# A change to a kernel

A Trainium2 kernel in raw Bass for eight cores. Each change is traced through the code before it is run; then its result is given, and at the end why.

## The inputs

From the reference program:

~~~python
kernel_name = 'mk_seq_preln_d1_jaxref_1024_af4056'
def setup_inputs(seed: int = 0):
    np.random.seed(seed)
    _w = jnp.asarray
    def _L0_attn_setup():
        import jax, jax.numpy as jnp
        import numpy as np
        import math
        HIDDEN = 1024
        HEADS = 16
        HEAD = HIDDEN // HEADS
        B, N = (2, 2048)
        NEG_INF = -10000.0
        key = jax.random.key(seed)
        k1, k2, k3, k4, k5 = jax.random.split(key, 5)
        s = 1.0 / math.sqrt(HIDDEN)
        return {'encodings': jax.random.normal(k1, (B, N, HIDDEN), dtype=jnp.float32), 'attn_w': jax.random.uniform(k2, (3 * HIDDEN, HIDDEN), minval=-s, maxval=s, dtype=jnp.float32), 'attn_b': jax.random.uniform(k3, (3 * HIDDEN,), minval=-s, maxval=s, dtype=jnp.float32), 'out_w': jax.random.uniform(k4, (HIDDEN, HIDDEN), minval=-s, maxval=s, dtype=jnp.float32), 'out_b': jax.random.uniform(k5, (HIDDEN,), minval=-s, maxval=s, dtype=jnp.float32)}
    _L0_attn_in = _L0_attn_setup()
    def _L0_ffn_setup():
        import jax, jax.numpy as jnp
        import numpy as np
        D_MODEL = 1024
        M = 64
        INNER = 16
        key = jax.random.key(seed)
        ks = jax.random.split(key, 9)
        def init(k, shape, fan_in):
            bound = 1.0 / np.sqrt(fan_in)
            return jax.random.uniform(k, shape, jnp.float32, -bound, bound)
        x = jax.random.normal(ks[0], (16, 4096, D_MODEL), dtype=jnp.float32)
        Win = init(ks[1], (D_MODEL, M), D_MODEL)
        bin_ = init(ks[2], (M,), D_MODEL)
        W1 = init(ks[3], (M, INNER), 1)
        b1 = init(ks[4], (M, INNER), 1)
        W2 = init(ks[5], (M, INNER), INNER)
        b2 = init(ks[6], (M,), INNER)
        Wout = init(ks[7], (M, D_MODEL), M)
        bout = init(ks[8], (D_MODEL,), M)
        return {'x': x, 'Win': Win, 'bin_': bin_, 'W1': W1, 'b1': b1, 'W2': W2, 'b2': b2, 'Wout': Wout, 'bout': bout}
    _L0_ffn_in = _L0_ffn_setup()
    _d = {
        "L0_attn_encodings": _L0_attn_in["encodings"],
        "L0_attn_attn_w": _L0_attn_in["attn_w"],
        "L0_attn_attn_b": _L0_attn_in["attn_b"],
        "L0_attn_out_w": _L0_attn_in["out_w"],
        "L0_attn_out_b": _L0_attn_in["out_b"],
        "L0_ffn_Win": _L0_ffn_in["Win"],
        "L0_ffn_bin_": _L0_ffn_in["bin_"],
        "L0_ffn_W1": _L0_ffn_in["W1"],
        "L0_ffn_b1": _L0_ffn_in["b1"],
        "L0_ffn_W2": _L0_ffn_in["W2"],
        "L0_ffn_b2": _L0_ffn_in["b2"],
        "L0_ffn_Wout": _L0_ffn_in["Wout"],
        "L0_ffn_bout": _L0_ffn_in["bout"],
    }
    _x0 = _d["L0_attn_encodings"]
    _d["L0_attn_encodings"] = jax.random.normal(jax.random.fold_in(jax.random.key(seed), 1), (32, 2048, 1024), dtype=_x0.dtype)
    del _x0
    return _d
~~~

## The kernel

This version passes the check below. Parts that the changes do not touch are left out, as marked.

~~~python
import numpy as np
import ml_dtypes
import concourse.bass as bass
import concourse.mybir as mybir
from concourse.bass_utils import run_bass_kernel_spmd
from contextlib import ExitStack
from collections import namedtuple
F32 = mybir.dt.float32
BF16 = mybir.dt.bfloat16
AF = mybir.ActivationFunctionType
ALU = mybir.AluOpType
NSEQ = 4
T = 2048
D = 1024
NH = 16
NP = 8
NG = 4
QB = 512
Step = namedtuple("Step", "kind i a b half")
PSF_KINDS = ("QK", "V", "T1", "T2", "CT", "OP", "SC", "FC", "WO", "BR")
def rounds_of(i):
    nkt = 4 * (i % NG + 1)
    return [(i, u, k0, k0 == 0, k0 + 2 == nkt) for u in range(NP) for k0 in range(0, nkt, 2)]
def tokens(i, nst):
    epi, nx = i - 1, i + 1
    has_n, has_e = nx < nst, 0 <= epi < nst
    C, H = [], []
    def chain(kind, st, a=0, b=0, need=0, side=()):
        C.append((kind, st, a, b, need, list(side)))
    def short(kind, st, a, b, need, side=()):
        H.append((kind, st, a, b, need, list(side)))
    def ls1(t):
        return [("LS", nx, 0, t)] if has_n else []
    def xb(t):
        return [("XB", epi, t, 0)] if has_e else []
    if i == 0:
# ... lines 37 to 44 left out
        lead = len(C)
        C[lead - 8][5].extend(ls1(0) + ls1(1) + [("LR", nx, 0, 0)])
        C[lead - 7][5].extend([("LN", nx, 0, 0)])
        for r in range(2):
            chain("BR", 0, r, 0)
    elif i < nst:
        extra = [ls1(0), ls1(1) + ([("LR", nx, 0, 0)] if has_n else []),
                 xb(0) + ([("LN", nx, 0, 0)] if has_n else []), xb(1)]
        for t in range(4):
            chain("V", i, t, 1, side=extra[t])
        chain("QK", i, 7, 0, side=xb(2))
        chain("QK", i, 7, 1, side=xb(3))
        lead = len(C)
    else:
        lead = 0
    op0 = len(C)
    if has_e:
        for t in range(4):
            for r in range(2):
                chain("OP", epi, t, r)
            C[-1][5].append(("LS", epi, 1, t))
        C[op0 + 3][5].append(("LR", epi, 1, 0))
        C[op0 + 4][5].append(("LN", epi, 1, 0))
        C[op0 + 7][5].append(("LR", epi, 1, 1))
    if has_n:
        for t in range(4):
            for h in range(2):
                side = []
                if h == 1:
                    if t < 2:
                        side.append(("LX", nx, t + 2, 0))
                    elif nx + 1 < nst:
                        side.append(("LX", nx + 1, t - 2, 0))
                    if t == 0:
                        side += [("LN", nx, 0, 1), ("LS", nx, 0, 2)]
                    elif t == 1:
                        side += [("LS", nx, 0, 3), ("LR", nx, 0, 1), ("LN", nx, 0, 2)]
                    elif t == 2:
                        side += [("LN", nx, 0, 3)]
                short("T1", nx, t, h, lead + (2 * t if has_e else 0), side)
    nt1 = len(H)
    if has_n:
        for u in range(3):
            for k in range(2):
                chain("QK", nx, u, k, need=nt1)
    if has_e:
        for t in range(4):
            for h in range(2):
                side = [("LN", epi, 1, t + 1)] if h == 1 and t < 3 else []
                short("T2", epi, t, h, op0 + (6, 7, 9, 10)[t] if has_n else op0 + 8, side)
        chain("SC", epi, need=len(H), side=[("RE", epi, j, 0) for j in range(0 if has_n else 8)])
    v0 = len(C)
    if has_n:
        for t in range(4):
            chain("V", nx, t, 0, need=nt1,
                  side=[("RE", epi, 2 * t + j, 0) for j in range(2)] if has_e else [])
    if has_e:
        chain("FC", epi)
        for t in range(4):
            for r in range(2):
                short("WO", epi, t, r, len(C) + (t if has_n else 0))
    if has_n:
        for u in range(3, 7):
            for k in range(2):
                chain("QK", nx, u, k, need=nt1)
    return C, H
SHORT_NS = {"T1": 240, "T2": 240, "CT": 240, "WO": 216}
CHAIN_NS = 1730
def plan(nst):
    out = []
    def add(kind, i, a=0, b=0, half=-1):
        out.append(Step(kind, i, a, b, half))
    def put(tok, which=None):
        kind, st, a, b, _, side = tok
        if which is None:
            add(kind, st, a, b, 2)
        else:
            add(kind, st, a, b, which)
        if which in (None, 1):
            for k in side:
                add(*k)
    for t in range(4):
        add("LX", 0, t)
    for t in range(4):
# ... lines 129 to 131 left out
        if t == 1:
            add("LN", 0, 0, 0)
    for t in range(4):
        for h in range(2):
            add("T1", 0, t, h, 2)
        if t < 3:
            add("LN", 0, 0, t + 1)
        if t < 2:
            add("LX", 1, t)
    for k in range(2):
        add("QK", 0, 0, k, 2)
    for t in range(4):
        add("V", 0, t, 0, 2)
# ... lines 145 to 147 left out
    for i in range(nst + 1):
        C, H = tokens(i, nst)
        total = len(C) * CHAIN_NS
        rs = rounds_of(i) if i < nst else []
        if i >= 1:
            for t in range(4):
                add("LXR", i - 1, t)
            for t in range(4 if i == nst else 0):
                add("XB", i - 1, t)
        nc_, nh, halfway, spent = 0, 0, False, 0.0
        wts = [1.0 + (0.5 if r[3] else 0.0) for r in rs]
        acc = 0.0
        pend = None
        def take_short():
            nonlocal nh
            if nh < len(H) and H[nh][4] <= nc_:
                put(H[nh])
                nh += 1
                return True
            return False
        def take_half():
            nonlocal nc_, halfway, spent
            if nc_ >= len(C) or C[nc_][4] > nh:
                return False
            put(C[nc_], 1 if halfway else 0)
            spent += CHAIN_NS / 2
            if halfway:
                nc_ += 1
            halfway = not halfway
            return True
        for m, (_, u, k0, first, last) in enumerate(rs):
# ... lines 179 to 182 left out
            if first and (i > 0 or u > 0):
                add("CT", *((i, u - 1) if u else (i - 1, 7)), 0, 2)
            else:
                take_short()
            if first and spent < acc * total - CHAIN_NS / 4:
                take_half()
            add("A", i, n)
            while spent < acc * total - CHAIN_NS / 4:
                if not take_half() and not take_short():
                    break
            n += 1
        if i == nst:
            add("CT", i - 1, 7, 0, 2)
        while nc_ < len(C) or nh < len(H):
            if not take_short():
                assert take_half(), (i, nc_, nh)
        assert not halfway
    return out
class Waiter:
    def __init__(self, engine):
        self.engine = engine
        self.seen = {}
    def wait_ge(self, sem, value):
        if value > self.seen.get(sem.num, 0):
            self.engine.wait_ge(sem, value)
            self.seen[sem.num] = value
def build_program(nseq=NSEQ):
    nc = bass.Bass(target_bir_lowering=False, dynamic_dma_scratch_size=8192)
    def din(name, shape, dt=F32):
        return nc.dram_tensor(name, shape, dt, kind="ExternalInput").ap()
    x_h = din("x", [nseq, T, D])
    out_h = nc.dram_tensor("out", [nseq, T, D], F32, kind="ExternalOutput").ap()
# ... lines 215 to 227 left out
    ident_h = din("ident", [128, 128], BF16)
    tril_h = din("tril", [128, 128], BF16)
    nst = nseq * NG
    steps = plan(nst)
    rounds = [r for i in range(nst) for r in rounds_of(i)]
    with ExitStack() as st:
        def sb(name, shape, dt):
            return st.enter_context(nc.sbuf_tensor(name, shape, dt))
# ... lines 236 to 242 left out
        s_v = sb("s_v", [128, 16 * NH * 65], BF16)
        s_q = sb("s_q", [128, NP * QB], BF16)
        s_xlnT = sb("s_xlnT", [128, 8 * QB], BF16)
        s_ct = [sb(f"s_ct{i}", [128, 8 * QB], BF16) for i in range(2)]
# ... lines 247 to 249 left out
        s_xln = [sb(f"s_xln{i}", [128, 1024], BF16) for i in range(2)]
        s_combn = sb("s_combn", [128, 512], BF16)
# ... lines 252 to 254 left out
        s_id = sb("s_id", [128, 128], BF16)
# ... lines 256 to 263 left out
        s_mv = [sb(f"s_mv{i}", [128, 8], F32) for i in range(2)]
        s_rs = [sb(f"s_rs{i}", [128, 4], F32) for i in range(2)]
        s_rc = sb("s_rc", [128, 8], F32)
        psS = st.enter_context(nc.psum_tensor("psS", [128, 2048], F32))
        psO = st.enter_context(nc.psum_tensor("psO", [128, 1024], F32))
        psF = [st.enter_context(nc.psum_tensor(f"psF{i}", [128, 512], F32)) for i in range(2)]
# ... lines 270 to 283 left out
        def masked_kts(i, k0):
            return [kt for kt in (k0, k0 + 1) if kt >= 4 * (i % NG)]
# ... lines 286 to 289 left out
        def on_act(s):
            return s.kind in ("QK", "V") and s.i % NG in (1, 2) and s.i > 0
        def sem(name):
            return st.enter_context(nc.semaphore(name))
        full = [sem(f"psF{f}_full") for f in range(2)]
        free = [sem(f"psF{f}_free") for f in range(2)]
        scored, expd, masked = sem("scored"), sem("expd"), sem("masked")
        attended, recipd, normed = sem("attended"), sem("recipd"), sem("normed")
# ... lines 298 to 301 left out
        xlnd = [sem(f"xln{k}") for k in range(2)]
        relud, biased = sem("relud"), sem("biased")
        consts, init = sem("consts_in"), sem("init_done")
# ... lines 305 to 312 left out
        def tok0(i):
            return divmod(i, NG)[0], divmod(i, NG)[1] * QB
        def half_cols(buf, h, t):
            return buf[:, 4 * h * QB:4 * (h + 1) * QB].rearrange("p (c t) -> p c t", c=4)[
                :, :, t * 128:(t + 1) * 128]
        def psum_ready(w, key):
            w.wait_ge(full[bank[key]], nth[key] + 1)
        def out_of_psum(w, key):
            w.wait_ge(free[bank[key]], nth[key] + 1)
        def x_source(i, t):
            return (s_xr[t], ld_xr[t], 16) if i == 0 and t >= 2 else (
                s_xl[t % 2], ld_xl[t % 2], 16 * (1 if i == 0 else 2 * i + t // 2))
        def sync(e):
            w = Waiter(e)
            for s in steps:
                i, t = s.i, s.a
                if s.kind == "LX":
                    dst, arrived, _ = x_source(i, t)
                    if i == 1 and t < 2:
                        w.wait_ge(xlnd[0], 2 * t + 2)
                    elif i >= 1:
                        w.wait_ge(xlnd[0], 8 * i + 2 * t - 2 if t >= 2 else 8 * i - 8 + 2 * t + 6)
                    sq, o = tok0(i)
                    e.dma_start(dst[:, :], x_h[sq, o + t * 128:o + (t + 1) * 128, :]).then_inc(arrived, 16)
                elif s.kind == "LXR":
                    if i == 0:
# ... lines 339 to 341 left out
                        else:
                            w.wait_ge(xlnd[0], 2 * t + 2)
# ... lines 344 to 347 left out
                elif s.kind == "WO" and s.b == 1:
# ... lines 349 to 352 left out
            for t in range(4):
                w.wait_ge(stored[t], 16 * nst)
        def tensor(e):
            w = Waiter(e)
            def chain(s, f, lhs, rhs, rows=128):
                for c in range(0 if s.half != 1 else 4, 8 if s.half != 0 else 4):
                    mm = e.matmul(psF[f][0:rows, :], lhs(c), rhs(c), start=c == 0, stop=c == 7,
                                  skip_group_check=True)
                    if c == 7:
                        mm.then_inc(full[f], 1)
            def transposes(f, buf, h):
                pf = psF[f][:, :].bitcast(BF16)
                for c in range(4):
                    cc = 4 * h + c
                    mm = e.transpose(pf[:, c * 128:(c + 1) * 128], buf[:, cc * 128:(cc + 1) * 128], s_id[:, :])
                mm.then_inc(full[f], 1)
            w.wait_ge(consts, 16 * 7)
            for s in steps:
# ... lines 371 to 393 left out
                elif s.kind == "A":
# ... lines 395 to 404 left out
                    for j in range(2):
# ... lines 406 to 412 left out
                        P = s_probs[(a % 2) * 2 + j]
                        for hi in range(2):
                            hh = 2 * u + hi
                            for t in range(m, 4):
                                mm = e.matmul(psO[:, hi * 512 + t * 65:hi * 512 + (t + 1) * 65],
# ... lines 418 to 420 left out
                                              stop=last and j == 1 and t == 3, skip_group_check=True)
                    mm.then_inc(attended, 1)
                elif s.kind == "QK":
                    if i == 0 and s.half != 1:
                        w.wait_ge(ld_wqk[a], 16)
                    for t in range(4):
                        for h in range(2):
                            out_of_psum(w, ("T1", i, t, h))
# ... lines 429 to 431 left out
                elif s.kind == "V":
                    if i == 0 and s.half != 1:
                        w.wait_ge(ld_wv[b], 16)
                    for h in range(2):
                        out_of_psum(w, ("T1", i, a, h))
                    chain(s, f, lambda c: s_xlnT[:, c * QB + a * 128:c * QB + (a + 1) * 128],
                          lambda c: s_wv[:, b * 4096 + c * 512:b * 4096 + (c + 1) * 512])
                elif s.kind == "T1" or s.kind == "T2":
                    k = 0 if s.kind == "T1" else 1
                    w.wait_ge(xlnd[k], 8 * i + 2 * a + b + 1)
                    transposes(f, s_xln[k], b)
                elif s.kind == "CT":
                    w.wait_ge(normed, 2 * (i * NP + a + 1))
                    transposes(f, s_combn, 0)
                elif s.kind == "OP":
                    for u in range(NP):
                        out_of_psum(w, ("CT", i, u, 0))
# ... lines 449 to 451 left out
                elif s.kind == "SC":
                    for t in range(4):
                        for h in range(2):
                            out_of_psum(w, ("T2", i, t, h))
# ... lines 456 to 479 left out
        def evacuate(e, w, s):
            i, a, b = s.i, s.a, s.b
            key = s[:4]
            f = bank[key]
            act = on_act(s)
            if s.kind == "QK":
                dst = (s_k[:, a * T + (i % NG) * QB:a * T + (i % NG + 1) * QB] if b
                       else s_q[:, a * QB:(a + 1) * QB])
                bias = s_bqk[:, a + 8 * b:a + 8 * b + 1]
                w.wait_ge(consts, 16 * 7)
                psum_ready(w, key)
                if act:
                    e.activation(dst, psF[f][:, :], AF.Identity, bias=bias).then_inc(free[f], 1)
                else:
                    e.tensor_scalar(dst, psF[f][:, :], bias, None, ALU.add).then_inc(free[f], 1)
                return
            if s.kind == "V":
                tt = (i % NG) * 4 + a
                dst = s_v[:, (tt * NH + 8 * b) * 65:(tt * NH + 8 * b + 8) * 65].rearrange(
                    "p (h l) -> p h l", l=65)[:, :, 0:64]
                src = psF[f][:, :].rearrange("p (h l) -> p h l", l=64)
            else:
                src = psF[f][:, :].bitcast(BF16)[:, 0:512]
                if s.kind == "CT":
                    dst = s_ct[i % 2][:, a * QB:(a + 1) * QB]
                else:
                    dst = half_cols(s_xlnT if s.kind == "T1" else s_ct[i % 2], b, a)
                    src = src.rearrange("p (c t) -> p c t", c=4)
            psum_ready(w, key)
            if act:
                e.copy(dst, src).then_inc(free[f], 1)
            else:
                e.tensor_copy(dst, src).then_inc(free[f], 1)
        def vector(e):
            w = Waiter(e)
# ... lines 515 to 519 left out
            for s in steps:
                i, a, b = s.i, s.a, s.b
                key = s[:4]
                if s.kind == "A":
# ... lines 524 to 528 left out
                    for hi in range(2):
                        ov = psO[:, hi * 512:hi * 512 + 260].rearrange("p (t l) -> p t l", l=65)
                        e.reciprocal(s_rc[:, hi * 4:hi * 4 + 4].unsqueeze(2), ov[:, :, 64:65]).then_inc(recipd, 1)
                    if unit:
                        psum_ready(w, ("CT", *divmod(unit - 1, NP), 0))
                    for hi in range(2):
                        ov = psO[:, hi * 512:hi * 512 + 260].rearrange("p (t l) -> p t l", l=65)
                        rc = s_rc[:, hi * 4:hi * 4 + 4].unsqueeze(2)
                        dst = s_combn[:, :].rearrange("p (t h l) -> p t h l", t=4, h=2)[:, :, hi, :]
                        w.wait_ge(recipd, 2 * unit + hi + 1)
                        e.tensor_tensor(dst, ov[:, :, 0:64], rc.broadcast_to([128, 4, 64]),
                                        ALU.mult).then_inc(normed, 1)
                elif s.kind == "LS":
                    if a:
# ... lines 543 to 546 left out
                    for h in range(2):
                        if a:
                            out_of_psum(w, ("OP", i, b, h))
                        e.bn_stats(s_st[a][:, b * 12 + h * 6:b * 12 + h * 6 + 6],
                                   src[:, h * 512:(h + 1) * 512]).then_inc(stat[a], 1)
                        nstat[a] += 1
                    w.wait_ge(stat[a], nstat[a])
                    e.bn_aggr(s_mv[a][:, b * 2:b * 2 + 2], s_st[a][:, b * 12:b * 12 + 12]).then_inc(mean[a], 1)
                elif s.kind == "LN":
                    src = s_xr[b] if a else x_source(i, b)[0]
                    w.wait_ge(rstd[a], 2 * i + b // 2 + 1)
                    for h in range(2):
                        if b:
                            psum_ready(w, ("T2" if a else "T1", i, b - 1, h))
                        elif i:
                            psum_ready(w, ("T2" if a else "T1", i - 1, 3, h))
                        e.tensor_scalar(s_xln[a][:, h * 512:(h + 1) * 512], src[:, h * 512:(h + 1) * 512],
                                        s_mv[a][:, b * 2:b * 2 + 1], s_rs[a][:, b:b + 1],
                                        ALU.subtract, ALU.mult).then_inc(xlnd[a], 1)
                elif s.half == 0:
                    continue
                elif s.kind in ("QK", "V", "T1", "T2", "CT"):
                    if not on_act(s):
                        evacuate(e, w, s)
                elif s.kind == "OP" or s.kind == "WO":
                    xr = s_xr[a][:, b * 512:(b + 1) * 512]
                    w.wait_ge(biased, 8 * i + 2 * a + b + 1)
                    psum_ready(w, key)
                    e.tensor_tensor(xr, psF[bank[key]][:, :], xr, ALU.add).then_inc(free[bank[key]], 1)
                elif s.kind == "SC":
                    if i:
                        w.wait_ge(relud, 8 * i)
                    w.wait_ge(consts, 16 * 7)
                    psum_ready(w, key)
                    e.tensor_scalar(s_s[:, :], psF[bank[key]][:, :], s_bin[:, 0:1], None,
                                    ALU.add).then_inc(free[bank[key]], 1)
                elif s.kind == "FC":
                    if i:
# ... lines 585 to 587 left out
                    e.tensor_scalar(s_g[0:64, :], psF[bank[key]][0:64, :], s_b2[:, 0:1], None,
                                    ALU.add).then_inc(free[bank[key]], 1)
                elif s.kind == "BR":
                    psum_ready(w, key)
                    e.tensor_copy(s_ob[:, a * 512:(a + 1) * 512],
                                  psF[bank[key]][:, :]).then_inc(free[bank[key]], 1)
        def scalar(e):
            w = Waiter(e)
            e.dma_start(s_id[:, :], ident_h).then_inc(consts, 16)
            for dst, src in ((s_tril, tril_h), (s_bqk, bqk_h), (s_w1, w1_h), (s_b1, b1_h), (s_bin, bin_h),
                             (s_b2, b2_h)):
                e.dma_start(dst[:, :], src).then_inc(consts, 16)
            for s in steps:
                i, a, b = s.i, s.a, s.b
                if s.kind == "S":
                    _, u, k0, _, _ = rounds[a]
                    for j in range(2):
                        c0 = max(0, k0 + j - 4 * (i % NG)) * 128
                        pv = s_probs[(a % 2) * 2 + j][:, :].rearrange("p (h c) -> p h c", h=2)
                        sv = psS[:, j * 1024:(j + 1) * 1024].rearrange("p (h c) -> p h c", h=2)
                        if a >= 2:
                            w.wait_ge(attended, a - 1)
                        w.wait_ge(scored, 2 * a + j + 1)
                        e.activation(pv[:, :, c0:512], sv[:, :, c0:512], AF.Exp, bias=0.0,
                                     scale=0.125).then_inc(expd, 1)
                elif s.kind == "LR":
                    w.wait_ge(init, 1)
                    w.wait_ge(mean[a], 4 * i + 2 * b + 2)
                    var = s_mv[a][:, b * 4:b * 4 + 4].rearrange("p (j k) -> p j k", k=2)[:, :, 1:2]
                    rs = s_rs[a][:, 2 * b:2 * b + 2]
                    e.activation(rs.unsqueeze(2), var, AF.Ln, bias=s_eps[:, 0:1]).then_inc(lnd[a], 1)
                    w.wait_ge(lnd[a], 2 * i + b + 1)
                    e.activation(rs, rs, AF.Exp, scale=-0.5).then_inc(rstd[a], 1)
                elif s.kind == "RE":
                    out_of_psum(w, ("SC", i, 0, 0))
                    w.wait_ge(consts, 16 * 7)
                    e.activation(s_ct[i % 2][:, a * QB:(a + 1) * QB], s_s[:, :], AF.Relu,
                                 bias=s_b1[:, a:a + 1], scale=s_w1[:, a:a + 1]).then_inc(relud, 1)
                elif s.kind in ("QK", "V", "T1", "T2", "CT") and s.half != 0 and on_act(s):
                    evacuate(e, w, s)
        def gpsimd(e):
            w = Waiter(e)
            def wqk(u):
                e.dma_start(s_wqk[:, u * 2048:(u + 1) * 2048], wqk_h[u]).then_inc(ld_wqk[u], 16)
            def wv(r):
                e.dma_start(s_wv[:, r * 4096:(r + 1) * 4096], wv_h[r]).then_inc(ld_wv[r], 16)
            wqk(0)
            wv(0)
            for u in range(1, 4):
                wqk(u)
            wv(1)
            for u in range(4, 8):
                wqk(u)
            for r in range(2):
                e.dma_start(s_ow[:, r * 4096:(r + 1) * 4096], ow_h[r]).then_inc(ld_ow[r], 16)
            e.dma_start(s_win[:, :].rearrange("p (c f) -> p c f", c=8),
                        win_h.rearrange("(c p) f -> p c f", c=8)).then_inc(ld_ffn, 16)
            e.dma_start(s_fmat[:, :].rearrange("p (c f) -> p c f", c=8),
                        fmat_h.rearrange("(c p) f -> p c f", c=8)).then_inc(ld_ffn, 16)
            e.dma_start(s_wout[:, :], wout_h).then_inc(ld_ffn, 16)
            e.dma_start(bvb[:, 0:8], bv_h).then_inc(ld_row, 16)
            e.dma_start(obr[0:1, 0:1024], ob_h).then_inc(ld_row, 16)
            w.wait_ge(consts, 16 * 7)
            for s in steps:
                i, a, b = s.i, s.a, s.b
                if s.kind == "S":
                    _, u, k0, _, _ = rounds[a]
                    g = i % NG
                    for j in range(2):
                        m = k0 + j - 4 * g
                        if m < 0:
                            continue
                        pv = s_probs[(a % 2) * 2 + j][:, :].rearrange("p (h c) -> p h c", h=2)
                        dg = pv[:, :, m * 128:(m + 1) * 128]
                        tri = s_tril[:, :].unsqueeze(1).broadcast_to([128, 2, 128])
                        w.wait_ge(expd, 2 * a + j + 1)
                        e.tensor_tensor(dg, dg, tri, ALU.mult).then_inc(masked, 1)
                elif s.kind == "XB":
                    for r in range(2):
                        out_of_psum(w, ("BR", 0, r, 0))
                    w.wait_ge(ld_xr[a], 16 * (i + 1 + (a >= 2)))
                    for h in range(2):
                        c = slice(h * 512, (h + 1) * 512)
                        e.tensor_tensor(s_xr[a][:, c], s_xr[a][:, c], s_ob[:, c], ALU.add).then_inc(biased, 1)
# ... lines 672 to 677 left out
def prep_inputs(inputs):
# ... lines 679 to 697 left out
        np.stack([wq, wk], axis=3).transpose(2, 1, 0, 3, 4).reshape(NP, 128, 2048))
    def by_half(w):
        return np.ascontiguousarray(
            w.reshape(8, 128, 2, 512).transpose(2, 1, 0, 3).reshape(2, 128, 4096))
    bqk = np.ascontiguousarray(
        np.concatenate([ab[q_rows].reshape(8, 128), ab[k_rows].reshape(8, 128)], axis=0).T)
    def halves(w):
        return np.ascontiguousarray(
            np.concatenate([w[:, 0::2], w[:, 1::2]], axis=0).astype(np.float32))
# ... lines 707 to 712 left out
    return {
# ... lines 714 to 723 left out
        "ident": np.eye(128, dtype=ml_dtypes.bfloat16),
        "tril": (kk[:, None] <= kk[None, :]).astype(ml_dtypes.bfloat16),
    }
def kernel(**inputs):
    x = np.asarray(inputs["L0_attn_encodings"])
    shared = prep_inputs(inputs)
    nc = build_program(NSEQ)
    in_maps = []
    for core in range(8):
        m = dict(shared)
        m["x"] = np.ascontiguousarray(x[core * NSEQ:(core + 1) * NSEQ])
        in_maps.append(m)
    res = run_bass_kernel_spmd(nc, in_maps, core_ids=list(range(8)))
    return np.concatenate([r["out"] for r in res.results], axis=0)
~~~

## The check

Each version is built for the chip and then run in the instruction-level simulator with its race detector on. The run must end, and the outputs must be finite and agree with the reference within bounds. A version can fail by a data race, a semaphore race, a deadlock, NaN or inf, wrong values, a read of memory that it has not written, or a refusal by the build. The simulator fills memory that was never written with NaN and refuses most reads of bytes that still belong to an earlier tile.

## Change 1, to the kernel above

~~~diff
--- before.py
+++ after.py
@@ -17,7 +17,7 @@
 NG = 4
 QB = 512
 Step = namedtuple("Step", "kind i a b half")
-PSF_KINDS = ("QK", "V", "T1", "T2", "CT", "OP", "SC", "FC", "WO", "BR")
+PSF_KINDS = ("QK", "V", "OP", "SC", "FC", "WO", "BR")
 def rounds_of(i):
     nkt = 4 * (i % NG + 1)
     return [(i, u, k0, k0 == 0, k0 + 2 == nkt) for u in range(NP) for k0 in range(0, nkt, 2)]
@@ -25,14 +25,10 @@
     epi, nx = i - 1, i + 1
     has_n, has_e = nx < nst, 0 <= epi < nst
     C, H = [], []
-    def chain(kind, st, a=0, b=0, need=0, side=()):
-        C.append((kind, st, a, b, need, list(side)))
-    def short(kind, st, a, b, need, side=()):
-        H.append((kind, st, a, b, need, list(side)))
-    def ls1(t):
-        return [("LS", nx, 0, t)] if has_n else []
-    def xb(t):
-        return [("XB", epi, t, 0)] if has_e else []
+    def chain(kind, st, a=0, b=0, side=()):
+        C.append((kind, st, a, b, 0, list(side)))
+    def after(n, *side):
+        C[min(n, len(C) - 1)][5].extend(side)
     if i == 0:
         for u in (1, 2, 3):
             for k in range(2):
@@ -43,17 +39,13 @@
             for k in range(2):
                 chain("QK", 0, u, k)
         lead = len(C)
-        C[lead - 8][5].extend(ls1(0) + ls1(1) + [("LR", nx, 0, 0)])
-        C[lead - 7][5].extend([("LN", nx, 0, 0)])
         for r in range(2):
             chain("BR", 0, r, 0)
     elif i < nst:
-        extra = [ls1(0), ls1(1) + ([("LR", nx, 0, 0)] if has_n else []),
-                 xb(0) + ([("LN", nx, 0, 0)] if has_n else []), xb(1)]
         for t in range(4):
-            chain("V", i, t, 1, side=extra[t])
-        chain("QK", i, 7, 0, side=xb(2))
-        chain("QK", i, 7, 1, side=xb(3))
+            chain("V", i, t, 1)
+        for k in range(2):
+            chain("QK", i, 7, k)
         lead = len(C)
     else:
         lead = 0
@@ -62,65 +54,55 @@
         for t in range(4):
             for r in range(2):
                 chain("OP", epi, t, r)
-            C[-1][5].append(("LS", epi, 1, t))
-        C[op0 + 3][5].append(("LR", epi, 1, 0))
-        C[op0 + 4][5].append(("LN", epi, 1, 0))
-        C[op0 + 7][5].append(("LR", epi, 1, 1))
-    if has_n:
-        for t in range(4):
-            for h in range(2):
-                side = []
-                if h == 1:
-                    if t < 2:
-                        side.append(("LX", nx, t + 2, 0))
-                    elif nx + 1 < nst:
-                        side.append(("LX", nx + 1, t - 2, 0))
-                    if t == 0:
-                        side += [("LN", nx, 0, 1), ("LS", nx, 0, 2)]
-                    elif t == 1:
-                        side += [("LS", nx, 0, 3), ("LR", nx, 0, 1), ("LN", nx, 0, 2)]
-                    elif t == 2:
-                        side += [("LN", nx, 0, 3)]
-                short("T1", nx, t, h, lead + (2 * t if has_e else 0), side)
-    nt1 = len(H)
     if has_n:
         for u in range(3):
             for k in range(2):
-                chain("QK", nx, u, k, need=nt1)
+                chain("QK", nx, u, k)
+    sc = len(C)
     if has_e:
-        for t in range(4):
-            for h in range(2):
-                side = [("LN", epi, 1, t + 1)] if h == 1 and t < 3 else []
-                short("T2", epi, t, h, op0 + (6, 7, 9, 10)[t] if has_n else op0 + 8, side)
-        chain("SC", epi, need=len(H), side=[("RE", epi, j, 0) for j in range(0 if has_n else 8)])
-    v0 = len(C)
+        chain("SC", epi)
     if has_n:
         for t in range(4):
-            chain("V", nx, t, 0, need=nt1,
-                  side=[("RE", epi, 2 * t + j, 0) for j in range(2)] if has_e else [])
+            chain("V", nx, t, 0)
     if has_e:
         chain("FC", epi)
         for t in range(4):
             for r in range(2):
-                short("WO", epi, t, r, len(C) + (t if has_n else 0))
+                H.append(("WO", epi, t, r, len(C) + (t if has_n else 0), []))
     if has_n:
         for u in range(3, 7):
             for k in range(2):
-                chain("QK", nx, u, k, need=nt1)
+                chain("QK", nx, u, k)
+    if has_n:
+        first = lead - 6
+        after(first, ("LS", nx, 0, 0), ("LS", nx, 0, 1), ("LR", nx, 0, 0))
+        after(first + 1, ("LN", nx, 0, 0), ("LX", nx, 2, 0))
+        after(first + 2, ("LN", nx, 0, 1), ("LX", nx, 3, 0))
+        after(lead - 1, ("T1", nx, 0, 0), ("T1", nx, 1, 0), ("LS", nx, 0, 2), ("LS", nx, 0, 3), ("LR", nx, 0, 1))
+        after(lead + 1, ("LN", nx, 0, 2), ("T1", nx, 2, 0))
+        after(lead + 2, ("LN", nx, 0, 3), ("T1", nx, 3, 0))
+        if nx + 1 < nst:
+            after(lead + 4, ("LX", nx + 1, 0, 0), ("LX", nx + 1, 1, 0))
+    if has_e:
+        for t in range(4):
+            after(max(lead - 5, 0) + t, ("XB", epi, t, 0))
+            after(op0 + 2 * t + 1, ("LS", epi, 1, t))
+        after(op0 + 3, ("LR", epi, 1, 0))
+        after(op0 + 4, ("LN", epi, 1, 0), ("T2", epi, 0, 0), ("LN", epi, 1, 1), ("T2", epi, 1, 0))
+        after(op0 + 7, ("LR", epi, 1, 1))
+        after(min(op0 + 8, sc - 1), ("LN", epi, 1, 2), ("T2", epi, 2, 0), ("LN", epi, 1, 3), ("T2", epi, 3, 0))
+        for j in range(8):
+            after(sc + (j // 2 if has_n else 0), ("RE", epi, j, 0))
     return C, H
-SHORT_NS = {"T1": 240, "T2": 240, "CT": 240, "WO": 216}
 CHAIN_NS = 1730
 def plan(nst):
     out = []
-    def add(kind, i, a=0, b=0, half=-1):
+    def add(kind, i, a=0, b=0, half=2):
         out.append(Step(kind, i, a, b, half))
-    def put(tok, which=None):
+    def put(tok, which=2):
         kind, st, a, b, _, side = tok
-        if which is None:
-            add(kind, st, a, b, 2)
-        else:
-            add(kind, st, a, b, which)
-        if which in (None, 1):
+        add(kind, st, a, b, which)
+        if which:
             for k in side:
                 add(*k)
     for t in range(4):
@@ -129,19 +111,15 @@
         add("LS", 0, 0, t)
         if t % 2:
             add("LR", 0, 0, t // 2)
-        if t == 1:
-            add("LN", 0, 0, 0)
+            for q in (t - 1, t):
+                add("LN", 0, 0, q)
+                add("T1", 0, q)
+    for t in range(2):
+        add("LX", 1, t)
+    for k in range(2):
+        add("QK", 0, 0, k)
     for t in range(4):
-        for h in range(2):
-            add("T1", 0, t, h, 2)
-        if t < 3:
-            add("LN", 0, 0, t + 1)
-        if t < 2:
-            add("LX", 1, t)
-    for k in range(2):
-        add("QK", 0, 0, k, 2)
-    for t in range(4):
-        add("V", 0, t, 0, 2)
+        add("V", 0, t, 0)
     flat = [r for i in range(nst) for r in rounds_of(i)]
     add("S", 0, 0)
     n = 0
@@ -157,7 +135,6 @@
         nc_, nh, halfway, spent = 0, 0, False, 0.0
         wts = [1.0 + (0.5 if r[3] else 0.0) for r in rs]
         acc = 0.0
-        pend = None
         def take_short():
             nonlocal nh
             if nh < len(H) and H[nh][4] <= nc_:
@@ -167,7 +144,7 @@
             return False
         def take_half():
             nonlocal nc_, halfway, spent
-            if nc_ >= len(C) or C[nc_][4] > nh:
+            if nc_ >= len(C):
                 return False
             put(C[nc_], 1 if halfway else 0)
             spent += CHAIN_NS / 2
@@ -180,22 +157,18 @@
             take_short()
             if n + 1 < len(flat):
                 add("S", flat[n + 1][0], n + 1)
-            if first and (i > 0 or u > 0):
-                add("CT", *((i, u - 1) if u else (i - 1, 7)), 0, 2)
-            else:
-                take_short()
-            if first and spent < acc * total - CHAIN_NS / 4:
+            if spent < acc * total - CHAIN_NS / 4 and first:
                 take_half()
             add("A", i, n)
+            if last:
+                add("CT", i, u)
             while spent < acc * total - CHAIN_NS / 4:
-                if not take_half() and not take_short():
+                if not take_half():
                     break
             n += 1
-        if i == nst:
-            add("CT", i - 1, 7, 0, 2)
         while nc_ < len(C) or nh < len(H):
             if not take_short():
-                assert take_half(), (i, nc_, nh)
+                take_half()
         assert not halfway
     return out
 class Waiter:
@@ -207,7 +180,7 @@
             self.engine.wait_ge(sem, value)
             self.seen[sem.num] = value
 def build_program(nseq=NSEQ):
-    nc = bass.Bass(target_bir_lowering=False, dynamic_dma_scratch_size=8192)
+    nc = bass.Bass(target_bir_lowering=False, dynamic_dma_scratch_size=4096)
     def din(name, shape, dt=F32):
         return nc.dram_tensor(name, shape, dt, kind="ExternalInput").ap()
     x_h = din("x", [nseq, T, D])
@@ -225,7 +198,6 @@
     b2_h = din("b2", [64, 1])
     fmat_h = din("fmat", [D, 64])
     wout_h = din("wout_aug", [65, D])
-    ident_h = din("ident", [128, 128], BF16)
     tril_h = din("tril", [128, 128], BF16)
     nst = nseq * NG
     steps = plan(nst)
@@ -247,12 +219,11 @@
         s_probs = [sb(f"s_probs{i}", [128, 1024], BF16) for i in range(4)]
         s_xl = [sb(f"s_xl{i}", [128, 1024], F32) for i in range(2)]
         s_xr = [sb(f"s_xr{i}", [128, 1024], F32) for i in range(4)]
-        s_xln = [sb(f"s_xln{i}", [128, 1024], BF16) for i in range(2)]
-        s_combn = sb("s_combn", [128, 512], BF16)
+        s_xln = [[sb(f"s_xln{i}{k}", [128, 1024], BF16) for k in range(2)] for i in range(2)]
+        s_combn = [sb(f"s_combn{k}", [128, 512], BF16) for k in range(2)]
         s_g = sb("s_g", [65, 512], BF16)
         s_s = sb("s_s", [128, 512], F32)
         s_ob = sb("s_ob", [128, 1024], BF16)
-        s_id = sb("s_id", [128, 128], BF16)
         s_tril = sb("s_tril", [128, 128], BF16)
         s_bqk = sb("s_bqk", [128, 16], F32)
         s_w1 = sb("s_w1", [128, 8], F32)
@@ -301,6 +272,9 @@
         rstd = [sem(f"rstd{k}") for k in range(2)]
         xlnd = [sem(f"xln{k}") for k in range(2)]
         relud, biased = sem("relud"), sem("biased")
+        xt_in = [sem(f"xlnT_from{k}") for k in range(2)]
+        x2t_in = [sem(f"x2lnT_from{k}") for k in range(2)]
+        ct_in = [sem(f"ct_from{k}") for k in range(2)]
         consts, init = sem("consts_in"), sem("init_done")
         ld_xl = [sem(f"xl{t}_in") for t in range(2)]
         ld_xr = [sem(f"xr{t}_in") for t in range(4)]
@@ -312,9 +286,8 @@
         blk = st.enter_context(nc.Block())
         def tok0(i):
             return divmod(i, NG)[0], divmod(i, NG)[1] * QB
-        def half_cols(buf, h, t):
-            return buf[:, 4 * h * QB:4 * (h + 1) * QB].rearrange("p (c t) -> p c t", c=4)[
-                :, :, t * 128:(t + 1) * 128]
+        def token_cols(buf, t):
+            return buf[:, :].rearrange("p (c t) -> p c t", c=8)[:, :, t * 128:(t + 1) * 128]
         def psum_ready(w, key):
             w.wait_ge(full[bank[key]], nth[key] + 1)
         def out_of_psum(w, key):
@@ -329,9 +302,9 @@
                 if s.kind == "LX":
                     dst, arrived, _ = x_source(i, t)
                     if i == 1 and t < 2:
-                        w.wait_ge(xlnd[0], 2 * t + 2)
+                        w.wait_ge(xlnd[0], t + 1)
                     elif i >= 1:
-                        w.wait_ge(xlnd[0], 8 * i + 2 * t - 2 if t >= 2 else 8 * i - 8 + 2 * t + 6)
+                        w.wait_ge(xlnd[0], 4 * i + t - 1)
                     sq, o = tok0(i)
                     e.dma_start(dst[:, :], x_h[sq, o + t * 128:o + (t + 1) * 128, :]).then_inc(arrived, 16)
                 elif s.kind == "LXR":
@@ -340,11 +313,33 @@
                             for r in range(2):
                                 psum_ready(w, ("BR", 0, r, 0))
                         else:
-                            w.wait_ge(xlnd[0], 2 * t + 2)
+                            w.wait_ge(xlnd[0], t + 1)
                     else:
                         w.wait_ge(stored[t], 16 * i)
                     sq, o = tok0(i)
                     e.dma_start(s_xr[t][:, :], x_h[sq, o + t * 128:o + (t + 1) * 128, :]).then_inc(ld_xr[t], 16)
+                elif s.kind == "T1":
+                    w.wait_ge(xlnd[0], 4 * i + t + 1)
+                    if i:
+                        for q in range(4):
+                            psum_ready(w, ("V", i - 1, q, 1))
+                        for k in range(2):
+                            psum_ready(w, ("QK", i - 1, 7, k))
+                    e.dma_start_transpose(token_cols(s_xlnT, t), s_xln[0][t % 2][:, :]).then_inc(xt_in[t % 2], 16)
+                elif s.kind == "T2":
+                    w.wait_ge(xlnd[1], 4 * i + t + 1)
+                    for r in range(2):
+                        psum_ready(w, ("OP", i, t, r))
+                    e.dma_start_transpose(token_cols(s_ct[i % 2], t),
+                                          s_xln[1][t % 2][:, :]).then_inc(x2t_in[t % 2], 16)
+                elif s.kind == "CT":
+                    unit = i * NP + t
+                    w.wait_ge(normed, 2 * (unit + 1))
+                    if i >= 2:
+                        psum_ready(w, ("FC", i - 2, 0, 0))
+                    e.dma_start_transpose(
+                        s_ct[i % 2][:, t * QB:(t + 1) * QB].rearrange("p (t k) -> p t k", t=4),
+                        s_combn[unit % 2][:, :]).then_inc(ct_in[unit % 2], 16)
                 elif s.kind == "WO" and s.b == 1:
                     out_of_psum(w, ("WO", i, t, 0))
                     out_of_psum(w, ("WO", i, t, 1))
@@ -360,13 +355,6 @@
                                   skip_group_check=True)
                     if c == 7:
                         mm.then_inc(full[f], 1)
-            def transposes(f, buf, h):
-                pf = psF[f][:, :].bitcast(BF16)
-                for c in range(4):
-                    cc = 4 * h + c
-                    mm = e.transpose(pf[:, c * 128:(c + 1) * 128], buf[:, cc * 128:(cc + 1) * 128], s_id[:, :])
-                mm.then_inc(full[f], 1)
-            w.wait_ge(consts, 16 * 7)
             for s in steps:
                 i, a, b = s.i, s.a, s.b
                 if s.kind in PSF_KINDS:
@@ -423,36 +411,26 @@
                 elif s.kind == "QK":
                     if i == 0 and s.half != 1:
                         w.wait_ge(ld_wqk[a], 16)
-                    for t in range(4):
-                        for h in range(2):
-                            out_of_psum(w, ("T1", i, t, h))
+                    for k in range(2):
+                        w.wait_ge(xt_in[k], 32 * (i + 1))
                     o = a * 2048 + b * 128
                     chain(s, f, lambda c: s_wqk[:, o + c * 256:o + c * 256 + 128],
                           lambda c: s_xlnT[:, c * QB:(c + 1) * QB])
                 elif s.kind == "V":
                     if i == 0 and s.half != 1:
                         w.wait_ge(ld_wv[b], 16)
-                    for h in range(2):
-                        out_of_psum(w, ("T1", i, a, h))
+                    w.wait_ge(xt_in[a % 2], 32 * i + 16 * (a // 2 + 1))
                     chain(s, f, lambda c: s_xlnT[:, c * QB + a * 128:c * QB + (a + 1) * 128],
                           lambda c: s_wv[:, b * 4096 + c * 512:b * 4096 + (c + 1) * 512])
-                elif s.kind == "T1" or s.kind == "T2":
-                    k = 0 if s.kind == "T1" else 1
-                    w.wait_ge(xlnd[k], 8 * i + 2 * a + b + 1)
-                    transposes(f, s_xln[k], b)
-                elif s.kind == "CT":
-                    w.wait_ge(normed, 2 * (i * NP + a + 1))
-                    transposes(f, s_combn, 0)
                 elif s.kind == "OP":
-                    for u in range(NP):
-                        out_of_psum(w, ("CT", i, u, 0))
+                    for k in range(2):
+                        w.wait_ge(ct_in[k], 64 * (i + 1))
                     ct = s_ct[i % 2]
                     chain(s, f, lambda c: ct[:, c * QB + a * 128:c * QB + (a + 1) * 128],
                           lambda c: s_ow[:, b * 4096 + c * 512:b * 4096 + (c + 1) * 512])
                 elif s.kind == "SC":
-                    for t in range(4):
-                        for h in range(2):
-                            out_of_psum(w, ("T2", i, t, h))
+                    for k in range(2):
+                        w.wait_ge(x2t_in[k], 32 * (i + 1))
                     w.wait_ge(ld_ffn, 48)
                     ct = s_ct[i % 2]
                     chain(s, f, lambda c: s_win[:, c * 128:(c + 1) * 128],
@@ -486,25 +464,17 @@
                 dst = (s_k[:, a * T + (i % NG) * QB:a * T + (i % NG + 1) * QB] if b
                        else s_q[:, a * QB:(a + 1) * QB])
                 bias = s_bqk[:, a + 8 * b:a + 8 * b + 1]
-                w.wait_ge(consts, 16 * 7)
+                w.wait_ge(consts, 16 * 6)
                 psum_ready(w, key)
                 if act:
                     e.activation(dst, psF[f][:, :], AF.Identity, bias=bias).then_inc(free[f], 1)
                 else:
                     e.tensor_scalar(dst, psF[f][:, :], bias, None, ALU.add).then_inc(free[f], 1)
                 return
-            if s.kind == "V":
-                tt = (i % NG) * 4 + a
-                dst = s_v[:, (tt * NH + 8 * b) * 65:(tt * NH + 8 * b + 8) * 65].rearrange(
-                    "p (h l) -> p h l", l=65)[:, :, 0:64]
-                src = psF[f][:, :].rearrange("p (h l) -> p h l", l=64)
-            else:
-                src = psF[f][:, :].bitcast(BF16)[:, 0:512]
-                if s.kind == "CT":
-                    dst = s_ct[i % 2][:, a * QB:(a + 1) * QB]
-                else:
-                    dst = half_cols(s_xlnT if s.kind == "T1" else s_ct[i % 2], b, a)
-                    src = src.rearrange("p (c t) -> p c t", c=4)
+            tt = (i % NG) * 4 + a
+            dst = s_v[:, (tt * NH + 8 * b) * 65:(tt * NH + 8 * b + 8) * 65].rearrange(
+                "p (h l) -> p h l", l=65)[:, :, 0:64]
+            src = psF[f][:, :].rearrange("p (h l) -> p h l", l=64)
             psum_ready(w, key)
             if act:
                 e.copy(dst, src).then_inc(free[f], 1)
@@ -529,12 +499,12 @@
                     for hi in range(2):
                         ov = psO[:, hi * 512:hi * 512 + 260].rearrange("p (t l) -> p t l", l=65)
                         e.reciprocal(s_rc[:, hi * 4:hi * 4 + 4].unsqueeze(2), ov[:, :, 64:65]).then_inc(recipd, 1)
-                    if unit:
-                        psum_ready(w, ("CT", *divmod(unit - 1, NP), 0))
+                    if unit >= 2:
+                        w.wait_ge(ct_in[unit % 2], 16 * (unit // 2))
                     for hi in range(2):
                         ov = psO[:, hi * 512:hi * 512 + 260].rearrange("p (t l) -> p t l", l=65)
                         rc = s_rc[:, hi * 4:hi * 4 + 4].unsqueeze(2)
-                        dst = s_combn[:, :].rearrange("p (t h l) -> p t h l", t=4, h=2)[:, :, hi, :]
+                        dst = s_combn[unit % 2][:, :].rearrange("p (t h l) -> p t h l", t=4, h=2)[:, :, hi, :]
                         w.wait_ge(recipd, 2 * unit + hi + 1)
                         e.tensor_tensor(dst, ov[:, :, 0:64], rc.broadcast_to([128, 4, 64]),
                                         ALU.mult).then_inc(normed, 1)
@@ -555,17 +525,18 @@
                 elif s.kind == "LN":
                     src = s_xr[b] if a else x_source(i, b)[0]
                     w.wait_ge(rstd[a], 2 * i + b // 2 + 1)
+                    done = x2t_in[b % 2] if a else xt_in[b % 2]
+                    if i or b >= 2:
+                        w.wait_ge(done, 32 * i + 16 * (b // 2))
                     for h in range(2):
-                        if b:
-                            psum_ready(w, ("T2" if a else "T1", i, b - 1, h))
-                        elif i:
-                            psum_ready(w, ("T2" if a else "T1", i - 1, 3, h))
-                        e.tensor_scalar(s_xln[a][:, h * 512:(h + 1) * 512], src[:, h * 512:(h + 1) * 512],
-                                        s_mv[a][:, b * 2:b * 2 + 1], s_rs[a][:, b:b + 1],
-                                        ALU.subtract, ALU.mult).then_inc(xlnd[a], 1)
+                        norm = e.tensor_scalar(s_xln[a][b % 2][:, h * 512:(h + 1) * 512],
+                                               src[:, h * 512:(h + 1) * 512],
+                                               s_mv[a][:, b * 2:b * 2 + 1], s_rs[a][:, b:b + 1],
+                                               ALU.subtract, ALU.mult)
+                    norm.then_inc(xlnd[a], 1)
                 elif s.half == 0:
                     continue
-                elif s.kind in ("QK", "V", "T1", "T2", "CT"):
+                elif s.kind in ("QK", "V"):
                     if not on_act(s):
                         evacuate(e, w, s)
                 elif s.kind == "OP" or s.kind == "WO":
@@ -576,7 +547,7 @@
                 elif s.kind == "SC":
                     if i:
                         w.wait_ge(relud, 8 * i)
-                    w.wait_ge(consts, 16 * 7)
+                    w.wait_ge(consts, 16 * 6)
                     psum_ready(w, key)
                     e.tensor_scalar(s_s[:, :], psF[bank[key]][:, :], s_bin[:, 0:1], None,
                                     ALU.add).then_inc(free[bank[key]], 1)
@@ -593,7 +564,6 @@
                                   psF[bank[key]][:, :]).then_inc(free[bank[key]], 1)
         def scalar(e):
             w = Waiter(e)
-            e.dma_start(s_id[:, :], ident_h).then_inc(consts, 16)
             for dst, src in ((s_tril, tril_h), (s_bqk, bqk_h), (s_w1, w1_h), (s_b1, b1_h), (s_bin, bin_h),
                              (s_b2, b2_h)):
                 e.dma_start(dst[:, :], src).then_inc(consts, 16)
@@ -620,10 +590,10 @@
                     e.activation(rs, rs, AF.Exp, scale=-0.5).then_inc(rstd[a], 1)
                 elif s.kind == "RE":
                     out_of_psum(w, ("SC", i, 0, 0))
-                    w.wait_ge(consts, 16 * 7)
+                    w.wait_ge(consts, 16 * 6)
                     e.activation(s_ct[i % 2][:, a * QB:(a + 1) * QB], s_s[:, :], AF.Relu,
                                  bias=s_b1[:, a:a + 1], scale=s_w1[:, a:a + 1]).then_inc(relud, 1)
-                elif s.kind in ("QK", "V", "T1", "T2", "CT") and s.half != 0 and on_act(s):
+                elif s.kind in ("QK", "V") and s.half != 0 and on_act(s):
                     evacuate(e, w, s)
         def gpsimd(e):
             w = Waiter(e)
@@ -647,7 +617,7 @@
             e.dma_start(s_wout[:, :], wout_h).then_inc(ld_ffn, 16)
             e.dma_start(bvb[:, 0:8], bv_h).then_inc(ld_row, 16)
             e.dma_start(obr[0:1, 0:1024], ob_h).then_inc(ld_row, 16)
-            w.wait_ge(consts, 16 * 7)
+            w.wait_ge(consts, 16 * 6)
             for s in steps:
                 i, a, b = s.i, s.a, s.b
                 if s.kind == "S":
@@ -721,7 +691,6 @@
         "b2": np.ascontiguousarray(b2.reshape(64, 1)),
         "fmat": fmat.reshape(D, 64),
         "wout_aug": np.ascontiguousarray(np.concatenate([wout, bout.reshape(1, D)], axis=0)),
-        "ident": np.eye(128, dtype=ml_dtypes.bfloat16),
         "tril": (kk[:, None] <= kk[None, :]).astype(ml_dtypes.bfloat16),
     }
 def kernel(**inputs):
~~~

### Trace

1. The diff, hunk by hunk.
- `PSF_KINDS` loses T1, T2 and CT, so those kinds no longer take a `psF` bank.
- `tokens`: `chain` loses `need`. `after(n, *side)` now hangs LS/LR/LN/LX/T1/T2/XB/RE on chain indices.
- `plan`: `half` defaults to 2. The prologue becomes LS, LR, LN, T1 per tile. CT follows each last `A`, and the tail CT goes.
- Scratch goes from 8192 to 4096. `ident`/`s_id` go. `s_xln` becomes 2x2 buffers and `s_combn` becomes two.
- New semaphores `xt_in`, `x2t_in`, `ct_in`, two each.
- `sync`: T1, T2 and CT become `dma_start_transpose`. `xlnd` now counts 4 per stage.
- `tensor`: waits on the DMA semaphores replace waits on evacuations.
- `evacuate`, `vector`, `scalar`, `gpsimd`: `consts` drops to 96, LN waits on the DMA semaphores, and only the second LN half increments.
- `prep_inputs`: `ident` is dropped.
- Lines are left out in `plan`, `prep_inputs`, `sync`, `tensor`, `tokens` and `vector`.

2. Constants. The scalar loop now issues six loads, so `16 * 6` is their full sum. The printed waits all agree.

3. Space. `s_xln` adds 4096 B per partition, `s_combn` adds 1024, and `s_id` frees 256: +4864. Scratch gives back 4096, so the net growth is 768 B. Some allocations are left out, so the total cannot be formed. Growth is small.

4. Are the transposes legal? All are bf16 SBUF to SBUF from SP, on 128 partitions. The Trainium skill's DMA page wants HWDGE, a 2-byte dtype and a partition count that is a multiple of 16. It also warns that two transposing streams corrupt each other. Here every transpose is issued from sync, which is one stream. The destination of T1 is `[128, 8, 128]` and that of CT `[128, 4, 128]`, which match 1024 and 512 input columns.

5. Can two DMAs in flight share one semaphore? T1 t=0 and t=2 both use `xt_in[0]`. LN(i,2) waits `32 * i + 16`, so T1(i,0) has landed before LN(i,2) can run, and T1(i,2) waits for that LN through `xlnd[0] >= 4i+3`. LN(i+1,0) waits 32(i+1). For CT, unit u waits `ct_in[u%2] >= 16*(u//2)` before the normalise that its DMA needs. Each count has one DMA behind it.

6. LN's first half carries no increment. VectorE is strict FIFO by the PSUM page, and the increment sits on the later instruction of that queue. LX(i,t) now waits `4*i + t - 1`: for i=2, t=0 this is 7, reached when LN(1,2), the last reader of `s_xl[0]`, ends. For t=3 it is 10, LN(2,1). The counts fit.

7. WAR on `s_xlnT` and `s_ct`. T1(i) waits V(i-1,q,1) and QK(i-1,7,k), the last readers. T2(i,t) waits both OP(i,t,r). CT(i) waits FC(i-2). RE waits for SC, which waits for every T2. Each overwrite is held back by a printed wait.

8. Does a PE wait sit ahead of the LN that feeds it? At i=0, the context implies QK u=1..7 plus V b=1, so lead is 18, with BR at 18 and 19. Chain 20 is then QK(1,0,0), and `after(lead + 2, ("LN", nx, 0, 3), ...)` hangs on that very chain. PE waits in QK(1,0,0) for T1(1,3), which needs an LN placed later in the list. Vector does not evacuate this QK, since `on_act` holds for i=1. The danger is an `A` with `last` between its two halves, where vector would wait on `attended`. There are 76 halves over total weight 20, giving targets after rounds 6, 7 and 8 of 34, 38 and 44. Halves 40 and 41 fall together in one `while` run, even if the left-out accumulator line shifts a round. No `A` separates them, so LN(1,0,3) and T1(1,3) can proceed.

9. Later stages: lead=6, T1 hangs on chains 5, 7 and 8, and QK(nx,0,0) is chain 14. Where nx exists, T2 hangs on op0+4 and op0+8, before SC at op0+14. In the last stage, sc=op0+8, so the second group hangs on op0+7, after LR there. The order holds.

10. Who emits XB? Before, `xb(t)` was used only under `elif i < nst`, and `plan` supplied the last stage with `for t in range(4 if i == nst else 0):` / `add("XB", i - 1, t)`. Those lines lie between the hunk ending at old line 147 and the one starting at 157, so they remain. The new `tokens` puts `after(max(lead - 5, 0) + t, ("XB", epi, t, 0))` under plain `if has_e`, which also holds at i=nst=16. Is XB(15,t) then emitted twice? At i=16, lead=0, C has OP 0..7, SC and FC, and the sides land on chains 0..3. Yes: four XB from `plan` before the chains, four more from the sides.

11. Running it. GpSimd's first pass for epi=15 makes 8 adds into `s_xr[0..3]`, taking `biased` from 120 to 128. The second pass has `out_of_psum(BR)` and `ld_xr[a] >= 16*(15+1+(a>=2))`, both already seen by its Waiter, so no wait is issued. It reads and rewrites `s_xr[a][:, c]` again, taking `biased` to 136.

12. Vector's OP(15,0,0) waits `biased >= 8*15+1 = 121`, met by the first add of the first pass, and then does `xr = psum + xr` in place on `s_xr[0][:, 0:512]`. The second XB add touches those bytes with no wait on that OP, and the OP does not wait for it. The list position after chain 0 orders nothing across engines. Later tiles are alike, and LS(15,1,t) reads the same buffers.

13. Values: even without overlap, `s_ob` would be added twice to the last 512 tokens of each core's last sequence; with overlap, an OP sum could be lost. `biased` rises from one engine only, so the waits are not a semaphore race. Nothing waits for an exact count, so nothing hangs.

14. Weighing: transpose handshakes and stage ordering close. The duplicated XB in stage 16 is unconditional and leaves GpSimd and VectorE read-modify-writes on `s_xr` unordered. The race detector should meet that before outputs are compared; wrong values rank second. The forecast is a data race on `s_xr` in the tail.

Verdict before the run: it fails with a data race (chance of passing: 4 in 100).

### Result

The version failed with a data race.

~~~text
RaceCondition: Single-core race (core 0)
READ(s_xr0) without proper synchronization with prior op WRITE(s_xr0) which is DVE instruction #1601, but this READ is only synchronized with DVE instructions through #1600.
Prior Instruction I-26851 : DVE TensorTensor out=[dt.float32@s_xr0_set:[[1024, 128], [1, 512]]] in=[dt.float32@psF0_set:[[512, 128], [1, 512]], dt.float32@s_xr0_set:[[1024, 128], [1, 512]]] op=AluOpType.add  update:S[psF0_free]++1
Current Instruction I-28170 :  PL TensorTensor out=[dt.float32@s_xr0_set:[[1024, 128], [1, 512]]] in=[dt.float32@s_xr0_set:[[1024, 128], [1, 512]], dt.bfloat16@s_ob_set:[[1024, 128], [1, 512]]] op=AluOpType.add  update:S[biased]++1
~~~

## Trying a fix

Steps 10 to 12 found this fault: the PL instruction reading `s_xr0` and updating `biased` is the repeated `XB(15,0)`; DVE #1601 is `OP(15,0,0)`, one beyond its synchronized #1600. Each XB must occur once, so `tokens` must omit it at `i == nst`, where `plan` supplies it.

~~~diff
--- before.py
+++ after.py
@@ -86,5 +86,6 @@
     if has_e:
         for t in range(4):
-            after(max(lead - 5, 0) + t, ("XB", epi, t, 0))
+            if i < nst:
+                after(lead - 5 + t, ("XB", epi, t, 0))
             after(op0 + 2 * t + 1, ("LS", epi, 1, t))
         after(op0 + 3, ("LR", epi, 1, 0))
~~~

Stages 1 to 15 keep XB on chains 1 to 4, and stage 16 keeps only the four from `plan`, ahead of its chains. `biased` then ends at 128, and each OP waits for its own single bias add. No space changes. The message lies in the tail, so earlier handshakes ran without a report; what remains is a fault in the last transposes and stores, or wrong values from a transpose layout. Both seem unlikely. Chance of passing: 90 in 100.

The patched version passed the check.

The run confirms that one XB per tile in stage 16 ends the race; it does not test the transposes alone, and the patched version was not run on a chip. The patch cures the fault and gives up nothing: stages 1 to 15 keep chains 1 to 4, and `max` served only stage 16. "`tokens` must omit it" is too strong: by the code, dropping the `add("XB", i - 1, t)` loop in `plan` would also leave one XB.

## Why change 1 failed

The message gives the rule: a read needs proper synchronization with the prior write. OP's wait on `biased` orders one XB per tile before it, but nothing orders a later XB after OP. Before the change, `xb(t)` was used only under `elif i < nst`, so the loop in `plan` supplied the last stage's only XB. A chip would be harmed: by the code `s_ob` is added twice, or an update is lost (not run).

The trace in hindsight. Steps 10 to 12 decided it. One wording is false, in step 1: "LS, LR, LN, T1 per tile". LR stands under `if t % 2`, once per pair of tiles. The other numbers recount: 768 B net, 76 halves over weight 20, `biased` 120, 128, 136, and the wait for 121. Step 8's lead of 18 and step 12's remark on LS rest partly on left-out lines. Step 13's doubled `s_ob` was not run. The patched version differs from the failing one only in that `tokens` adds no XB in stage 16, so the check accepts the transpose handshakes and chain placement of steps 5 to 9. That settles nothing about the chip.

To carry over. When a change moves the emission of a step under a wider condition, list every other place that emits that step and count emissions in the first and last stage, especially for an in-place add whose later reader waits on a count.
